# A first raw-Bass DLRM tower: table gathers, per-sample Gram matrices, pair packing and a three-layer MLP on five hand-synchronised engines

A Trainium2 kernel in raw Bass, reviewed for correctness before it was run.

## The reference

~~~python
import numpy as np
import jax
import jax.numpy as jnp
def _softmax(x, axis=-1):
    return jax.nn.softmax(x, axis=axis)
def _gelu(x):
    return jax.nn.gelu(x, approximate=True)
def _silu(x):
    return jax.nn.silu(x)
def _sigmoid(x):
    return jax.nn.sigmoid(x)
def _layernorm(x, axis=-1, eps=1e-05):
    m = jnp.mean(x, axis=axis, keepdims=True)
    v = jnp.var(x, axis=axis, keepdims=True)
    return (x - m) / jnp.sqrt(v + eps)
def _scatter_add(tgt, idx, src, axis=0):
    return tgt.at[idx].add(src)
def _segment_sum(src, seg, n):
    return jax.ops.segment_sum(src, seg, n)
kernel_name = 'mk_dlrm_tower_d1_rec_r8_317a8e'
def setup_inputs(seed: int=0):
    np.random.seed(seed)
    _w = jnp.asarray
    def _rec_inputs():
        import jax
        import jax.numpy as jnp
        _tk = jax.random.key(seed)
        ids = jnp.stack([jax.random.randint(jax.random.fold_in(_tk, 200 + f), (512,), 0, v, jnp.int32) for f, v in enumerate([12500, 1250, 1000, 1250, 1000, 1000, 12500, 125000, 1000, 12500, 12500, 1250, 1250, 1000, 1000, 12500, 1000, 1250, 1000, 12500, 12500, 12500, 1000, 1000, 1250, 1000])], axis=1)
        tbl_0 = 0.05 * jax.random.normal(jax.random.fold_in(_tk, 500 + 0), (12500, 128), jnp.float32)
        tbl_1 = 0.05 * jax.random.normal(jax.random.fold_in(_tk, 500 + 1), (1250, 128), jnp.float32)
        tbl_2 = 0.05 * jax.random.normal(jax.random.fold_in(_tk, 500 + 2), (1000, 128), jnp.float32)
        tbl_3 = 0.05 * jax.random.normal(jax.random.fold_in(_tk, 500 + 3), (1250, 128), jnp.float32)
        tbl_4 = 0.05 * jax.random.normal(jax.random.fold_in(_tk, 500 + 4), (1000, 128), jnp.float32)
        tbl_5 = 0.05 * jax.random.normal(jax.random.fold_in(_tk, 500 + 5), (1000, 128), jnp.float32)
        tbl_6 = 0.05 * jax.random.normal(jax.random.fold_in(_tk, 500 + 6), (12500, 128), jnp.float32)
        tbl_7 = 0.05 * jax.random.normal(jax.random.fold_in(_tk, 500 + 7), (125000, 128), jnp.float32)
        tbl_8 = 0.05 * jax.random.normal(jax.random.fold_in(_tk, 500 + 8), (1000, 128), jnp.float32)
        tbl_9 = 0.05 * jax.random.normal(jax.random.fold_in(_tk, 500 + 9), (12500, 128), jnp.float32)
        tbl_10 = 0.05 * jax.random.normal(jax.random.fold_in(_tk, 500 + 10), (12500, 128), jnp.float32)
        tbl_11 = 0.05 * jax.random.normal(jax.random.fold_in(_tk, 500 + 11), (1250, 128), jnp.float32)
        tbl_12 = 0.05 * jax.random.normal(jax.random.fold_in(_tk, 500 + 12), (1250, 128), jnp.float32)
        tbl_13 = 0.05 * jax.random.normal(jax.random.fold_in(_tk, 500 + 13), (1000, 128), jnp.float32)
        tbl_14 = 0.05 * jax.random.normal(jax.random.fold_in(_tk, 500 + 14), (1000, 128), jnp.float32)
        tbl_15 = 0.05 * jax.random.normal(jax.random.fold_in(_tk, 500 + 15), (12500, 128), jnp.float32)
        tbl_16 = 0.05 * jax.random.normal(jax.random.fold_in(_tk, 500 + 16), (1000, 128), jnp.float32)
        tbl_17 = 0.05 * jax.random.normal(jax.random.fold_in(_tk, 500 + 17), (1250, 128), jnp.float32)
        tbl_18 = 0.05 * jax.random.normal(jax.random.fold_in(_tk, 500 + 18), (1000, 128), jnp.float32)
        tbl_19 = 0.05 * jax.random.normal(jax.random.fold_in(_tk, 500 + 19), (12500, 128), jnp.float32)
        tbl_20 = 0.05 * jax.random.normal(jax.random.fold_in(_tk, 500 + 20), (12500, 128), jnp.float32)
        tbl_21 = 0.05 * jax.random.normal(jax.random.fold_in(_tk, 500 + 21), (12500, 128), jnp.float32)
        tbl_22 = 0.05 * jax.random.normal(jax.random.fold_in(_tk, 500 + 22), (1000, 128), jnp.float32)
        tbl_23 = 0.05 * jax.random.normal(jax.random.fold_in(_tk, 500 + 23), (1000, 128), jnp.float32)
        tbl_24 = 0.05 * jax.random.normal(jax.random.fold_in(_tk, 500 + 24), (1250, 128), jnp.float32)
        tbl_25 = 0.05 * jax.random.normal(jax.random.fold_in(_tk, 500 + 25), (1000, 128), jnp.float32)
        _rk = jax.random.fold_in(_tk, 7)
        r_dense_features = -0.000520686 + 1.00062 * jax.random.normal(jax.random.fold_in(_rk, 101), (512, 128), jnp.float32)
        W_top1 = 0.0405887 * jax.random.normal(jax.random.fold_in(_tk, 801), (607, 512), jnp.float32)
        W_top2 = 0.0441942 * jax.random.normal(jax.random.fold_in(_tk, 802), (512, 256), jnp.float32)
        W_top3 = 0.0625 * jax.random.normal(jax.random.fold_in(_tk, 803), (256, 1), jnp.float32)
        b_top1 = jnp.zeros((512,), jnp.float32)
        b_top2 = jnp.zeros((256,), jnp.float32)
        return (r_dense_features, ids, tbl_0, tbl_1, tbl_2, tbl_3, tbl_4, tbl_5, tbl_6, tbl_7, tbl_8, tbl_9, tbl_10, tbl_11, tbl_12, tbl_13, tbl_14, tbl_15, tbl_16, tbl_17, tbl_18, tbl_19, tbl_20, tbl_21, tbl_22, tbl_23, tbl_24, tbl_25, W_top1, b_top1, W_top2, b_top2, W_top3)
    r_dense_features, ids, tbl_0, tbl_1, tbl_2, tbl_3, tbl_4, tbl_5, tbl_6, tbl_7, tbl_8, tbl_9, tbl_10, tbl_11, tbl_12, tbl_13, tbl_14, tbl_15, tbl_16, tbl_17, tbl_18, tbl_19, tbl_20, tbl_21, tbl_22, tbl_23, tbl_24, tbl_25, W_top1, b_top1, W_top2, b_top2, W_top3 = _rec_inputs()
    def _L0_rec_setup():
        import jax, jax.numpy as jnp
        import numpy as np
        F = 26
        B, D = (2048, 128)
        _IU0, _IU1 = np.triu_indices(F + 1, k=1)
        _IU0 = jnp.asarray(_IU0)
        _IU1 = jnp.asarray(_IU1)
        key = jax.random.key(seed)
        k1, k2 = jax.random.split(key)
        dense_features = jax.random.normal(k1, (B, D), dtype=jnp.float32)
        sparse_features = jax.random.normal(k2, (B, F, D), dtype=jnp.float32)
        return {'dense_features': dense_features, 'sparse_features': sparse_features}
    _L0_rec_all = _L0_rec_setup()
    _L0_rec_in = {k: v for k, v in _L0_rec_all.items() if k in ()}
    del _L0_rec_all
    return {'r_dense_features': r_dense_features, 'ids': ids, 'tbl_0': tbl_0, 'tbl_1': tbl_1, 'tbl_2': tbl_2, 'tbl_3': tbl_3, 'tbl_4': tbl_4, 'tbl_5': tbl_5, 'tbl_6': tbl_6, 'tbl_7': tbl_7, 'tbl_8': tbl_8, 'tbl_9': tbl_9, 'tbl_10': tbl_10, 'tbl_11': tbl_11, 'tbl_12': tbl_12, 'tbl_13': tbl_13, 'tbl_14': tbl_14, 'tbl_15': tbl_15, 'tbl_16': tbl_16, 'tbl_17': tbl_17, 'tbl_18': tbl_18, 'tbl_19': tbl_19, 'tbl_20': tbl_20, 'tbl_21': tbl_21, 'tbl_22': tbl_22, 'tbl_23': tbl_23, 'tbl_24': tbl_24, 'tbl_25': tbl_25, 'W_top1': W_top1, 'b_top1': b_top1, 'W_top2': W_top2, 'b_top2': b_top2, 'W_top3': W_top3}
def reference(r_dense_features, ids, tbl_0, tbl_1, tbl_2, tbl_3, tbl_4, tbl_5, tbl_6, tbl_7, tbl_8, tbl_9, tbl_10, tbl_11, tbl_12, tbl_13, tbl_14, tbl_15, tbl_16, tbl_17, tbl_18, tbl_19, tbl_20, tbl_21, tbl_22, tbl_23, tbl_24, tbl_25, W_top1, b_top1, W_top2, b_top2, W_top3):
    import jax
    import jax.numpy as jnp
    def _L0_rec_ref(dense_features, sparse_features):
        import jax, jax.numpy as jnp
        import numpy as np
        F = 26
        B, D = (2048, 128)
        _IU0, _IU1 = np.triu_indices(F + 1, k=1)
        _IU0 = jnp.asarray(_IU0)
        _IU1 = jnp.asarray(_IU1)
        combined = jnp.concatenate([dense_features[:, None, :], sparse_features], axis=1)
        interactions = jnp.einsum('bfd,bgd->bfg', combined, combined)
        interactions_flat = interactions[:, _IU0, _IU1]
        return jnp.concatenate([dense_features, interactions_flat], axis=1)
    e = jnp.stack([tbl_0[ids[:, 0]], tbl_1[ids[:, 1]], tbl_2[ids[:, 2]], tbl_3[ids[:, 3]], tbl_4[ids[:, 4]], tbl_5[ids[:, 5]], tbl_6[ids[:, 6]], tbl_7[ids[:, 7]], tbl_8[ids[:, 8]], tbl_9[ids[:, 9]], tbl_10[ids[:, 10]], tbl_11[ids[:, 11]], tbl_12[ids[:, 12]], tbl_13[ids[:, 13]], tbl_14[ids[:, 14]], tbl_15[ids[:, 15]], tbl_16[ids[:, 16]], tbl_17[ids[:, 17]], tbl_18[ids[:, 18]], tbl_19[ids[:, 19]], tbl_20[ids[:, 20]], tbl_21[ids[:, 21]], tbl_22[ids[:, 22]], tbl_23[ids[:, 23]], tbl_24[ids[:, 24]], tbl_25[ids[:, 25]]], axis=1)
    z = _L0_rec_ref(r_dense_features, e)
    z = z.reshape(z.shape[0], -1)
    h = jnp.concatenate([z, r_dense_features], axis=1)
    h = jnp.maximum(h @ W_top1 + b_top1, 0.0)
    h = jnp.maximum(h @ W_top2 + b_top2, 0.0)
    y = h @ W_top3
    return y
_drawn_inputs = setup_inputs
def setup_inputs(seed=0):
    import zlib
    import numpy as np
    out = dict(_drawn_inputs(seed))
    spreads = {'b_top1': (0.0, 0.1), 'b_top2': (0.0, 0.1)}
    factors = {}
    for name, (base, spread) in spreads.items():
        noise = np.random.default_rng([zlib.crc32(name.encode()), seed]).standard_normal(out[name].shape)
        drawn = base * np.exp(spread * noise) if base else spread * noise
        out[name] = jnp.asarray(drawn.astype(out[name].dtype))
    for name, factor in factors.items():
        out[name] = (out[name] * factor).astype(out[name].dtype)
    return out
~~~

## The kernel

A first version; none has passed the check yet.

The kernel gathers 26 embedding rows per sample and transposes features on the tensor engine. The scalar and vector engines share the work of copying them into `xT`. It forms a 27x27 Gram matrix per sample with 32-column matmuls, turns the result batch-major with one 32x32 block transpose, and packs the upper triangle through seven rectangles whose unused entries meet zero weight rows. The MLP then runs in fp32 with features on partitions. The two dense weight blocks are pre-added into `wd`, and every hand-off is an explicit semaphore.

~~~python
import concourse.bass as bass
from concourse import mybir
from contextlib import ExitStack
import numpy as np
BATCH, FEATURES, DIM = 512, 27, 128
TABLES = FEATURES - 1
HIDDEN1, HIDDEN2 = 512, 256
TILE = 128
TILES = BATCH // TILE
QUAD = 32
GROUP = 4
GROUPS = [list(range(g, min(g + GROUP, FEATURES))) for g in range(0, FEATURES, GROUP)]
RECTS = [(1, 0, 14, 14, 13), (1, 0, 7, 7, 7), (1, 14, 7, 21, 6), (3, 0, 3, 3, 4), (3, 0, 2, 1, 2), (3, 3, 3, 4, 3), (1, 21, 5, 22, 5)]
STEP = 7
ROWS = sum(r[0] * r[2] * r[4] for r in RECTS)
KT = [(k, min(128, ROWS - k)) for k in range(0, ROWS, 128)]
def dlrm(nc, dense, ids, tables, w1, b1, w2, b2, w3, out):
    fp32 = mybir.dt.float32
    ALU = mybir.AluOpType
    ACT = mybir.ActivationFunctionType
    H1 = HIDDEN1 // 128
    H2 = HIDDEN2 // 128
    NK = len(KT) + 2
    ctx = ExitStack()
    with ctx:
        sb = lambda n, s, d=fp32: ctx.enter_context(nc.sbuf_tensor(n, s, d))
        pb = lambda n, s, d=fp32: ctx.enter_context(nc.psum_tensor(n, s, d))
        sem = lambda n: ctx.enter_context(nc.semaphore(n))
        ids_sb = sb("ids_sb", [128, TILES, TABLES], mybir.dt.int32)
        rows = sb("rows", [128, TILES, FEATURES, DIM])
        ident = sb("ident", [128, 128])
        ones = sb("ones", [128, 128])
        xT = sb("xT", [128, TILE, QUAD])
        dT = sb("dT", [128, TILE])
        gT = sb("gT", [128, FEATURES, QUAD])
        zc = sb("zc", [128, ROWS])
        zT = sb("zT", [128, len(KT), TILE])
        w1_sb = sb("w1_sb", [128, NK, HIDDEN1])
        wd = sb("wd", [128, HIDDEN1])
        w2_sb = sb("w2_sb", [128, H1, HIDDEN2])
        w3_sb = sb("w3_sb", [128, H2])
        b1_sb = sb("b1_sb", [128, H1])
        b2_sb = sb("b2_sb", [128, H2])
        h1 = sb("h1", [128, H1, TILE])
        h2 = sb("h2", [128, H2, TILE])
        y = sb("y", [1, TILES, TILE])
        pX = [pb(f"pX{i}", [128, GROUP, 128]) for i in range(2)]
        pG = pb("pG", [128, 2, 512])
        pZ = pb("pZ", [128, len(KT), TILE])
        pH = pb("pH", [128, H1, TILE])
        pH2 = pb("pH2", [128, H2, TILE])
        pY = pb("pY", [1, TILE])
        s_ids = sem("s_ids"); s_dense = sem("s_dense"); s_w = sem("s_w"); s_cst = sem("s_cst")
        s_rows = [[sem(f"s_rows{t}_{g}") for g in range(len(GROUPS))] for t in range(TILES)]
        s_tp = sem("s_tp"); s_xc = sem("s_xc"); s_pad = sem("s_pad")
        s_gram = sem("s_gram"); s_gt = sem("s_gt"); s_zp = sem("s_zp"); s_zc = sem("s_zc")
        s_h1p = sem("s_h1p"); s_h1 = sem("s_h1"); s_h2p = sem("s_h2p"); s_h2 = sem("s_h2")
        s_yp = sem("s_yp"); s_y = sem("s_y"); s_out = sem("s_out"); s_wd = sem("s_wd"); s_id = sem("s_id")
        s_gtd = sem("s_gtd")
        NG = len(GROUPS)
        def gT_rect(n, f0, nf, g0, ng):
            a = gT[:, f0:f0 + nf, g0:g0 + ng]
            p, fa, ga = a.ap
            return bass.AP(a.tensor, a.offset, [p, [STEP * (QUAD + 1), n], fa, ga])
        block = ctx.enter_context(nc.Block())
        @block.sync
        def _(sp):
            sp.dma_start(ids_sb[:], ids.rearrange("(p t) f -> p t f", t=TILES)).then_inc(s_ids, 16)
            sp.dma_start(rows[:, :, 0, :], dense.rearrange("(p t) d -> p t d", t=TILES)).then_inc(s_dense, 16)
            sp.dma_start(w1_sb[:], w1).then_inc(s_w, 16)
            sp.dma_start(w2_sb[:], w2.rearrange("(k p) n -> p k n", p=128)).then_inc(s_w, 16)
            with nc.allow_non_contiguous_dma(reason="small"):
                sp.dma_start(w3_sb[:], w3.rearrange("(k p) o -> p (k o)", p=128)).then_inc(s_w, 16)
                sp.dma_start(b1_sb[:], b1.rearrange("(k p) -> p k", p=128)).then_inc(s_w, 16)
                sp.dma_start(b2_sb[:], b2.rearrange("(k p) -> p k", p=128)).then_inc(s_w, 16)
            sp.wait_ge(s_y, TILES)
            sp.dma_start(out.rearrange("(p t) o -> o t p", t=TILES), y[:]).then_inc(s_out, 16) if False else None
            with nc.allow_non_contiguous_dma(reason="small"):
                sp.dma_start(out.rearrange("(p t) o -> o t p", t=TILES), y[:]).then_inc(s_out, 16)
            sp.wait_ge(s_out, 16)
        @block.gpsimd
        def _(pool):
            pool.memset(ones[:], 1.0).then_inc(s_cst, 1)
            pool.wait_ge(s_cst, 1)
            pool.affine_select(out=ident[:], in_=ones[:], compare_op=ALU.is_equal, fill=0.0, base=0,
                               pattern=[[-1, 128]], channel_multiplier=1).then_inc(s_id, 1)
            pool.wait_ge(s_ids, 16)
            for t in range(TILES):
                for g, group in enumerate(GROUPS):
                    for f in group:
                        if f:
                            pool.indirect_dma_start(
                                out=rows[:, t, f, :], out_offset=None, in_=tables[f - 1],
                                in_offset=bass.IndirectOffsetOnAxis(ap=ids_sb[:, t, f - 1:f], axis=0)).then_inc(s_rows[t][g], 16)
        @block.vector
        def _(dve):
            dve.memset(xT[:, :, FEATURES:QUAD], 0.0).then_inc(s_pad, 1)
            dve.wait_ge(s_w, 80)
            nc.vector.tensor_add(wd[:], w1_sb[:, NK - 2, :], w1_sb[:, NK - 1, :]).then_inc(s_wd, 1)
            for t in range(TILES):
                for g, group in enumerate(GROUPS):
                    if g % 2 == 1:
                        dve.wait_ge(s_tp, NG * t + g + 1)
                        if t:
                            dve.wait_ge(s_gram, t)
                        n = len(group)
                        nc.vector.tensor_copy(xT[:, :, group[0]:group[0] + n], pX[g % 2][:, 0:n, :].rearrange("p f b -> p b f")).then_inc(s_xc, 1)
                    else:
                        pass
                dve.wait_ge(s_gram, t + 1)
                if t:
                    dve.wait_ge(s_zp, t)
                nc.vector.transpose(gT[:], pG[:, :, 0:16 * FEATURES].rearrange("p h (m g) -> p g h m", g=FEATURES)).then_inc(s_gtd, 1)
                dve.wait_ge(s_gtd, t + 1)
                at = 0
                for n, f0, nf, g0, ng in RECTS:
                    size = nf * ng
                    src = gT_rect(n, f0, nf, g0, ng)
                    last = nc.vector.tensor_copy(zc[:, at:at + n * size].rearrange("p (n f g) -> p n f g", n=n, g=ng), src)
                    at += n * size
                last.then_inc(s_gt, 1)
        @block.scalar
        def _(act):
            for t in range(TILES):
                for g, group in enumerate(GROUPS):
                    if g % 2 == 0:
                        act.wait_ge(s_tp, NG * t + g + 1)
                        if t:
                            act.wait_ge(s_gram, t)
                        n = len(group)
                        nc.scalar.copy(xT[:, :, group[0]:group[0] + n], pX[g % 2][:, 0:n, :].rearrange("p f b -> p b f")).then_inc(s_xc, 1)
                        if g == 0:
                            if t:
                                act.wait_ge(s_h1p, t)
                            nc.scalar.copy(dT[:], pX[0][:, 0, :]).then_inc(s_xc, 1)
                act.wait_ge(s_zp, t + 1)
                for j, (_, k) in enumerate(KT):
                    nc.scalar.copy(zT[0:k, j, :], pZ[0:k, j, :]).then_inc(s_zc, 1)
                act.wait_ge(s_h1p, t + 1)
                for n in range(H1):
                    nc.scalar.activation(h1[:, n, :], pH[:, n, :], ACT.Relu, bias=b1_sb[:, n:n + 1]).then_inc(s_h1, 1)
                act.wait_ge(s_h2p, t + 1)
                for n in range(H2):
                    nc.scalar.activation(h2[:, n, :], pH2[:, n, :], ACT.Relu, bias=b2_sb[:, n:n + 1]).then_inc(s_h2, 1)
                act.wait_ge(s_yp, t + 1)
                nc.scalar.copy(y[:, t, :], pY[:]).then_inc(s_y, 1)
        @block.tensor
        def _(pe):
            pe.wait_ge(s_id, 1)
            pe.wait_ge(s_dense, 16)
            for t in range(TILES):
                for g, group in enumerate(GROUPS):
                    pe.wait_ge(s_rows[t][g], 16 * sum(1 for f in group if f))
                    done = t * (NG + 1) + g - 1 + (1 if g > 0 else 0)
                    if t * NG + g >= 2:
                        pe.wait_ge(s_xc, (t * (NG + 1) + (g - 1 + 1 if g >= 1 else 0)) if g >= 1 else t * (NG + 1))
                    for i, f in enumerate(group):
                        last = nc.tensor.transpose(pX[g % 2][:, i, :], rows[:, t, f, :], ident[:])
                    last.then_inc(s_tp, 1)
                pe.wait_ge(s_xc, (t + 1) * (NG + 1))
                if t == 0:
                    pe.wait_ge(s_pad, 1)
                if t:
                    pe.wait_ge(s_gt, t)
                for m in range(QUAD):
                    for s in range(4):
                        b = QUAD * s + m
                        c = (m % 16) * FEATURES
                        last = nc.tensor.matmul(pG[QUAD * s:QUAD * s + QUAD, m // 16, c:c + FEATURES], xT[:, b, :], xT[:, b, 0:FEATURES], start=True, stop=True)
                last.then_inc(s_gram, 1)
                pe.wait_ge(s_gt, t + 1)
                if t:
                    pe.wait_ge(s_zc, 3 * t)
                for j, (a, k) in enumerate(KT):
                    last = nc.tensor.transpose(pZ[0:k, j, :], zc[:, a:a + k], ident[:])
                last.then_inc(s_zp, 1)
                if t == 0:
                    pe.wait_ge(s_wd, 1)
                    pe.wait_ge(s_w, 80)
                pe.wait_ge(s_zc, 3 * (t + 1))
                if t:
                    pe.wait_ge(s_h1, H1 * t)
                for n in range(H1):
                    c = slice(n * 128, n * 128 + 128)
                    nc.tensor.matmul(pH[:, n, :], wd[:, c], dT[:], start=True, stop=False)
                    for j, (_, k) in enumerate(KT):
                        last = nc.tensor.matmul(pH[:, n, :], w1_sb[0:k, j, c], zT[0:k, j, :], start=False, stop=j == len(KT) - 1)
                last.then_inc(s_h1p, 1)
                pe.wait_ge(s_h1, H1 * (t + 1))
                if t:
                    pe.wait_ge(s_h2, H2 * t)
                for n in range(H2):
                    for k in range(H1):
                        last = nc.tensor.matmul(pH2[:, n, :], w2_sb[:, k, n * 128:n * 128 + 128], h1[:, k, :], start=k == 0, stop=k == H1 - 1)
                last.then_inc(s_h2p, 1)
                pe.wait_ge(s_h2, H2 * (t + 1))
                if t:
                    pe.wait_ge(s_y, t)
                for k in range(H2):
                    last = nc.tensor.matmul(pY[:], w3_sb[:, k:k + 1], h2[:, k, :], start=k == 0, stop=k == H2 - 1)
                last.then_inc(s_yp, 1)
def lay_w1(w):
    laid = np.zeros((128 * len(KT), HIDDEN1), w.dtype)
    first = [DIM]
    for f in range(FEATURES):
        first.append(first[f] + FEATURES - 1 - f)
    at = 0
    for n, f0, nf, g0, ng in RECTS:
        for k in range(n):
            for f in range(f0 + k * STEP, f0 + k * STEP + nf):
                for g in range(g0 + k * STEP, g0 + k * STEP + ng):
                    if f < g:
                        laid[at] = w[first[f] + g - f - 1]
                    at += 1
    row = first[-1]
    laid = np.concatenate([laid.reshape(len(KT), 128, HIDDEN1).transpose(1, 0, 2), np.zeros((128, 2, HIDDEN1), w.dtype)], 1)
    laid[:, -2] = w[0:DIM]
    laid[:, -1] = w[row:row + DIM]
    return laid
def kernel(**inputs):
    import concourse.bacc as bacc
    from concourse.bass_utils import run_bass_kernel_spmd
    nc = bacc.Bacc("TRN2", target_bir_lowering=False, num_devices=1)
    arrays = {n: np.ascontiguousarray(a) for n, a in inputs.items()}
    arrays["W_top1"] = lay_w1(arrays["W_top1"])
    ap = {n: nc.dram_tensor(n, a.shape, mybir.dt.from_np(a.dtype), kind="ExternalInput").ap() for n, a in arrays.items()}
    out = nc.dram_tensor("y_out", (BATCH, 1), mybir.dt.float32, kind="ExternalOutput").ap()
    dlrm(nc, ap["r_dense_features"], ap["ids"], [ap[f"tbl_{i}"] for i in range(TABLES)], ap["W_top1"], ap["b_top1"],
         ap["W_top2"], ap["b_top2"], ap["W_top3"], out)
    r = run_bass_kernel_spmd(nc, [arrays], core_ids=[0])
    return r.results[0]["y_out"]
~~~

## The check

The check is the build for the chip, then a run in the instruction-level simulator with its race detector on. The run must end, and the outputs must be finite and agree with the reference within bounds. The ways it can end:

A. it passes
B. a data race: two accesses to the same memory (SBUF, PSUM or DRAM) that nothing orders, a PSUM bank conflict among them
C. a semaphore race: a wait that different increments can meet, or an increment or clear that is not ordered with a wait and can change what the wait sees
D. deadlock or hang: instructions wait on each other for ever, whether the build finds the cycle, the simulator stops, or the run times out
E. NaN or inf turns up in an output or on the way
F. wrong values: finite, but they differ from the reference by more than the check allows
G. a read of memory that was never written or still holds another tile's data, or an access out of bounds
H. the build refuses the kernel: no space, an operand or instruction that the hardware rules do not allow, or a check of the builder such as low-precision accumulation
I. the chip stops the program with an error

## The review, before the run

**`pX` and `s_xc` (least trusted).** The tensor engine fills `pX[g % 2]`. ACT copies even groups out and also runs `nc.scalar.copy(dT[:], pX[0][:, 0, :]).then_inc(s_xc, 1)`. DVE copies odd groups. Both engines increment the one semaphore `s_xc`, eight times per tile: five from ACT and three from DVE. Before refilling a bank, PE waits for `t * (NG + 1) + g` when g >= 1.

- Tile 0, g = 2 waits for 2 and overwrites `pX[0]`. The bank is free only after ACT's g0 copy and its dT copy. Group 1 is already transposed, so DVE's increment may also arrive. g0 plus g1 makes 2 while dT still reads `pX[0]`.
- g = 3 waits for 3 and overwrites `pX[1]`, so it needs DVE's g1 copy. ACT alone can supply g0, dT and g2, which makes 3.
- g = 4 waits for 4 and needs ACT's g2. The set g0, dT, g1, g3 meets it.
- g = 5 has the same hole, and every later tile repeats the pattern.

Nothing orders the ACT increments against the DVE ones, so the count does not say which copy finished. Slow gathers probably make the usual arrival order harmless, but that is timing, not ordering. If the wrong set arrives, PE writes a bank that another engine is reading. The Trainium skill's PSUM page calls that a collision, with wrong data for the reader. A detector can report the ambiguous wait itself, or the resulting access to `pX`.

The full-tile wait `pe.wait_ge(s_xc, (t + 1) * (NG + 1))` is sound. All eight increments are needed, and none of the next tile can come before PE's next `s_tp`.

**Other semaphores.**
- `s_w`: five DMAs give 80 and every wait is for 80. ACT's biases are covered through `s_h1p`.
- `s_rows[t][g]`: 48 or 64 (48 for the first and last groups), always the full total.
- `s_zc` 3 per tile, `s_h1` 4, `s_h2` 2, `s_y` 1: waits match over four trips.
- No wait cycle found. The gathers depend only on `s_ids`, and ACT and DVE follow PE.

**Buffer reuse.**
- `xT` is rewritten after `s_gram >= t`, and its pad columns are set once under `s_pad`.
- `pG` is rewritten after `s_gt >= t`.
- `gT` read-after-write on DVE has `s_gtd`. Its rewrite is ordered through `s_gt`, then PE, then `s_gram`.
- `zc` is rewritten after `s_zp`.
- `dT` waits for `s_h1p`. `zT`, `h1` and `h2` are protected because ACT already waited for the matmuls that read them.
- `ones` to `ident` on GpSimd is ordered by `s_cst`.
- Only the last of seven `zc` copies increments `s_gt`. That relies on in-order DVE completion, which is acceptable.

**Space.** PSUM needs 2+2+1+1+1+1 = 8 banks if padded. SBUF use is about 100 KB per partition. Each Gram output lies in one bank, since 16 x 27 = 432 <= 512.

**Layout and values.** The rectangles give 182+49+42+36+12+27+25 = 373 entries. They hold all 351 pairs once, and the other 22 get zero rows in `lay_w1`. K tiles are 128, 128 and 117. `STEP * (QUAD + 1)` moves seven in both f and g. The second dense block starts at row 479, as it should. The `(p t)` split agrees for ids, dense and output. The `if False else None` line issues no DMA. All data but the int32 ids is fp32, and the accumulation groups in `pH` do not interleave, so their start flags are safe.

**Build doubts.** `nc.vector.transpose` takes a [128,27,2,16] PSUM view into a [128,27,32] output, which a strict shape check might refuse. The `p (k o)` merge for `w3` must accept a size-1 dimension. Both look plausible, but no line closes them.

Chances: A 0.08, B 0.21, C 0.52, D 0.02, E 0.01, F 0.02, G 0.02, H 0.11, I 0.01.

Forecast: C

## The result

The version failed with a semaphore race.

~~~text
SemaphoreRace: PE (I-586) waits for semaphore $133 s_xc >= 2, which can be met by Activation (I-464) (incremented it to 1), Activation (I-465) (incremented it to 2) and also by Activation (I-464) (incremented it to 1), DVE (I-386) (incremented it to 3): on hardware the wait may pass after either.
~~~

## The repair

A later version passed the same check. Against the failing version:

~~~diff
--- before.py
+++ after.py
@@ -52,7 +52,7 @@
         pY = pb("pY", [1, TILE])
         s_ids = sem("s_ids"); s_dense = sem("s_dense"); s_w = sem("s_w"); s_cst = sem("s_cst")
         s_rows = [[sem(f"s_rows{t}_{g}") for g in range(len(GROUPS))] for t in range(TILES)]
-        s_tp = sem("s_tp"); s_xc = sem("s_xc"); s_pad = sem("s_pad")
+        s_tp = sem("s_tp"); s_xa = sem("s_xa"); s_xd = sem("s_xd"); s_pad = sem("s_pad")
         s_gram = sem("s_gram"); s_gt = sem("s_gt"); s_zp = sem("s_zp"); s_zc = sem("s_zc")
         s_h1p = sem("s_h1p"); s_h1 = sem("s_h1"); s_h2p = sem("s_h2p"); s_h2 = sem("s_h2")
         s_yp = sem("s_yp"); s_y = sem("s_y"); s_out = sem("s_out"); s_wd = sem("s_wd"); s_id = sem("s_id")
@@ -104,7 +104,7 @@
                         if t:
                             dve.wait_ge(s_gram, t)
                         n = len(group)
-                        nc.vector.tensor_copy(xT[:, :, group[0]:group[0] + n], pX[g % 2][:, 0:n, :].rearrange("p f b -> p b f")).then_inc(s_xc, 1)
+                        nc.vector.tensor_copy(xT[:, :, group[0]:group[0] + n], pX[g % 2][:, 0:n, :].rearrange("p f b -> p b f")).then_inc(s_xd, 1)
                     else:
                         pass
                 dve.wait_ge(s_gram, t + 1)
@@ -128,11 +128,11 @@
                         if t:
                             act.wait_ge(s_gram, t)
                         n = len(group)
-                        nc.scalar.copy(xT[:, :, group[0]:group[0] + n], pX[g % 2][:, 0:n, :].rearrange("p f b -> p b f")).then_inc(s_xc, 1)
+                        nc.scalar.copy(xT[:, :, group[0]:group[0] + n], pX[g % 2][:, 0:n, :].rearrange("p f b -> p b f")).then_inc(s_xa, 1)
                         if g == 0:
                             if t:
                                 act.wait_ge(s_h1p, t)
-                            nc.scalar.copy(dT[:], pX[0][:, 0, :]).then_inc(s_xc, 1)
+                            nc.scalar.copy(dT[:], pX[0][:, 0, :]).then_inc(s_xa, 1)
                 act.wait_ge(s_zp, t + 1)
                 for j, (_, k) in enumerate(KT):
                     nc.scalar.copy(zT[0:k, j, :], pZ[0:k, j, :]).then_inc(s_zc, 1)
@@ -151,13 +151,15 @@
             for t in range(TILES):
                 for g, group in enumerate(GROUPS):
                     pe.wait_ge(s_rows[t][g], 16 * sum(1 for f in group if f))
-                    done = t * (NG + 1) + g - 1 + (1 if g > 0 else 0)
-                    if t * NG + g >= 2:
-                        pe.wait_ge(s_xc, (t * (NG + 1) + (g - 1 + 1 if g >= 1 else 0)) if g >= 1 else t * (NG + 1))
+                    if g % 2 == 0 and (t or g):
+                        pe.wait_ge(s_xa, 5 * t + (g // 2 + 1 if g else 0))
+                    if g % 2 == 1 and (t or g > 1):
+                        pe.wait_ge(s_xd, 3 * t + g // 2)
                     for i, f in enumerate(group):
                         last = nc.tensor.transpose(pX[g % 2][:, i, :], rows[:, t, f, :], ident[:])
                     last.then_inc(s_tp, 1)
-                pe.wait_ge(s_xc, (t + 1) * (NG + 1))
+                pe.wait_ge(s_xa, (t + 1) * 5)
+                pe.wait_ge(s_xd, (t + 1) * 3)
                 if t == 0:
                     pe.wait_ge(s_pad, 1)
                 if t:
~~~

## Why

**The fault.** One semaphore, `s_xc`, counted copies made by two engines. ACT's even-group copies, its `dT` copy and DVE's odd-group copies all ended in `.then_inc(s_xc, 1)`. Per tile that is five increments from ACT (g = 0, `dT`, 2, 4, 6) and three from DVE (g = 1, 3, 5). PE then used intermediate counts to decide that a particular `pX` bank was free.

For g >= 1 the wait value was `t * (NG + 1) + (g - 1 + 1 ...)`, which is 8t + g with NG = 7. For g = 0 it was 8t. The value 2 therefore occurs only at t = 0, g = 2, so the reported wait is the one before PE refills `pX[0]` with group 2. Group 0 in that bank has two readers: ACT's group-0 copy and `nc.scalar.copy(dT[:], pX[0][:, 0, :])`.

ACT's first two increments are exactly those copies (I-464 and I-465). DVE's first increment is the group-1 copy out of `pX[1]` (I-386). In the simulated run they took the count to 1, 2 and 3 in that order, so the wait was met by the right pair.

Nothing forces that order. After DVE's opening wait for the weights (`s_w` >= 80), which does not involve ACT, DVE's copy waits only for `s_tp` >= 2, and PE reaches that without waiting on `s_xc`, because `if t * NG + g >= 2` skips t = 0, g = 1. So I-464 plus I-386 also makes 2, with the `dT` copy not yet finished. These are the two sets the tool prints.

By the same count the g = 3 wait for 3 can be met by ACT alone (group 0, `dT`, group 2) before DVE has left `pX[1]`. The waits for g = 4, 5 and 6 have similar alternatives, and tiles 1 to 3 repeat g = 2 to 6. The tool reported only the first wait.

**The repair.** It splits the count into `s_xa` (incremented by ACT only) and `s_xd` (DVE only). Each engine's copies increment in its own program order, so a count names a specific copy:

- Even g waits for `5 * t + (g // 2 + 1 if g else 0)`. For g = 2, 4, 6 that is 5t + 2 (past group 0 and `dT`), 5t + 3 (past group 2) and 5t + 4 (past group 4). For g = 0 it is 5t, past the previous tile's group 6.
- Odd g waits for `3 * t + g // 2`. For g = 3 and 5 that is 3t + 1 (past group 1) and 3t + 2 (past group 3). For g = 1 it is 3t, past the previous tile's group 5.

Each wait names the last reader of the bank about to be refilled. This cures the missing order and does not merely silence the check.

The end-of-tile wait also had to be split, into 5(t + 1) and 3(t + 1), because its semaphore is gone. The old form, 8(t + 1), was unambiguous: it needs all eight increments of the tile. Removing `done` has nothing to do with the fault, since the variable was never read.

**What is not settled.** No run shows the wrong pair arriving, nor a collision on `pX`. Whether the tool would have named the waits at g = 3 to 6 after a fix at g = 2 alone is not run. The passing run covers the rest of the version, including the transpose view and the packing.

## On a chip

It could do harm: if the group-1 copy finishes before the `dT` copy, PE may write group 2 into `pX[0]` while ACT reads it, and `dT` may take feature 8 in place of the dense feature. The Trainium skill's PSUM page says a TensorE write and a ScalarE read of one bank and quadrant at once raise `PSUM_COLLISION` and give the reader wrong data. That the order allows this rests on the code; no chip run is shown, and how often it would happen is not known.

## The review in hindsight

The review was right, and its first worked case is the one the tool reports: "g0 plus g1 makes 2 while dT still reads `pX[0]`". What decided it was looking, wait by wait, for another set of ACT and DVE increments that reaches the count, and not just checking that the eight increments per tile add up.

It also cleared the end-of-tile wait for the right reason, that all eight increments are needed. Its view that the usual arrival order is harmless "but that is timing, not ordering" fits the counts 1, 2, 3 in the message.

One loose statement: it says PE waits for `t * (NG + 1) + g` when g >= 1, but the guard leaves out t = 0, g = 1. In tile 0 that gap lets group 1 reach DVE without any `s_xc` wait, so it does not weaken the finding. The two build doubts, the transpose view and the `w3` merge, proved unfounded: the later version keeps both lines and passed.

## What to carry to other kernels

When two engines increment one semaphore, list for each intermediate wait value every set of increments that can reach it; if more than one set can, the wait does not say which work is done. A wait for the full total of a round needs every increment of that round when no increment of a later round can come first. Where a wait must free one particular buffer, give each engine that reads the buffer its own semaphore and wait, for every such engine, for its last read of that buffer in its own order.
